# A change to a kernel

A Trainium2 kernel in Tile for eight cores. Each change is traced through the code before it is run; then its result is given, and at the end why.

## The inputs

The reference program's inputs, by name, type and shape, before any split over the cores:

~~~text
L0_attn_inputs: bfloat16 [2, 2048, 1024]
L0_attn_conv_w: bfloat16 [3, 1024, 768]
L0_attn_conv_b: bfloat16 [768]
L0_attn_wq: bfloat16 [256, 16, 64]
L0_attn_bq: bfloat16 [16, 64]
L0_attn_wk: bfloat16 [256, 16, 64]
L0_attn_bk: bfloat16 [16, 64]
L0_attn_wv: bfloat16 [256, 16, 64]
L0_attn_bv: bfloat16 [16, 64]
L0_attn_wo: bfloat16 [16, 64, 256]
L0_attn_bo: bfloat16 [256]
L0_attn_proj_w: bfloat16 [256, 1024]
L0_attn_proj_b: bfloat16 [1024]
L0_ffn_W_base: bfloat16 [1024, 1024]
L0_ffn_b_base: bfloat16 [1024]
L0_ffn_W_gate: bfloat16 [8, 1024]
L0_ffn_W_thr: bfloat16 [1, 1024]
L0_ffn_b_thr: bfloat16 [1]
L0_ffn_A: bfloat16 [8, 16, 1024]
L0_ffn_B: bfloat16 [8, 1024, 16]
~~~

## The kernel

This version passes the check below.

~~~python
import concourse.bass as bass
import concourse.tile as tile
from concourse import mybir
from concourse.replica_groups import PhysicalAddress, logical_to_physical_core_id
from concourse.kernels.custom_comms.operand import get_peer_info
F32 = mybir.dt.float32
BF = mybir.dt.bfloat16
ACT = mybir.ActivationFunctionType
ALU = mybir.AluOpType
AX = mybir.AxisListType
ET = mybir.EngineType
D = 1024
TOK = 512
NB = 4
EPS = 1e-5
def input_shard_spec():
    return {}
def _gather_plan(arm):
    rank = arm.logical % 8
    base = arm.logical - rank
    node = arm.node_id_4
    def pa_of(r):
        return PhysicalAddress.from_phys(logical_to_physical_core_id(base + r, node), node_id=node)
    root = pa_of(0)
    counts = [bin(get_peer_info(pa_of(r), root).peer_dma_mask).count("1") for r in range(1, 8)]
    peer = None if rank == 0 else get_peer_info(arm.pa, root)
    return rank, peer, sum(counts)
class Buf:
    def __init__(self, sch, group, shape, dt):
        self.sch, self.group, self.shape, self.dt = sch, group, shape, dt
        self.users, self.left, self.slot, self.tile, self.end = 0, 0, None, None, 0.0
    def __getitem__(self, i):
        return self.tile[i]
class Op:
    __slots__ = ("eng", "cost", "fn", "deps", "bufs", "prio", "fin", "idx", "kids", "wait")
class Sched:
    XLAT, SLAT, WIN = 0.16, 0.07, 0.12
    def __init__(self, groups):
        self.ops, self.writers, self.readers = [], {}, {}
        self.groups = groups
        self.free = {k: [0.0] * n for k, (_, n) in groups.items()}
        self.t_eng = {}
        self.avail = {}
        self.min_start = 0.0
    def buf(self, group, shape, dt):
        return Buf(self, group, shape, dt)
    def op(self, eng, cost, fn, r=(), w=(), prio=0):
        o = Op()
        o.eng, o.cost, o.fn, o.prio, o.idx, o.fin, o.kids = eng, cost, fn, prio, len(self.ops), None, []
        deps = set()
        for k in r:
            deps.update(self.writers.get(k, ()))
        for k in w:
            deps.update(self.writers.get(k, ()))
            deps.update(self.readers.get(k, ()))
        for k in r:
            self.readers.setdefault(k, []).append(o)
        for k in w:
            if self.readers.get(k):
                self.writers[k] = []
                self.readers[k] = []
            self.writers.setdefault(k, []).append(o)
        deps.discard(o)
        o.deps = list(deps)
        keys = {id(k): k for k in (*r, *w)}.values()
        o.bufs = [k for k in keys if isinstance(k, Buf)]
        for k in o.bufs:
            k.users += 1
        o.wait = max([self.avail.get(k, 0.0) for k in keys if not isinstance(k, Buf)], default=0.0)
        self.ops.append(o)
        return o
    def run(self):
        for o in self.ops:
            for k in o.bufs:
                k.left = k.users
        pend = {o: len(o.deps) for o in self.ops}
        for o in self.ops:
            for d in o.deps:
                d.kids.append(o)
        ready = [o for o in self.ops if not pend[o]]
        left = len(self.ops)
        self.log = []
        while left:
            cand = []
            for o in ready:
                t = max(self.t_eng.get(o.eng, 0.0), o.wait)
                for d in o.deps:
                    t = max(t, d.fin + (self.SLAT if d.eng == o.eng else self.XLAT))
                need = {}
                for k in o.bufs:
                    if k.slot is None:
                        need[k.group] = need.get(k.group, 0) + 1
                for gname, n in need.items():
                    fr = sorted(self.free[gname])
                    t = max(t, fr[n - 1])
                if t < 1e8:
                    cand.append((t, o))
            assert cand, "no op can be placed"
            tmin = min(c[0] for c in cand)
            t, o = min((c for c in cand if c[0] <= tmin + self.WIN), key=lambda c: (c[1].prio, c[0], c[1].idx))
            for k in o.bufs:
                if k.slot is None:
                    fr = self.free[k.group]
                    i = min(range(len(fr)), key=lambda j: fr[j])
                    fr[i] = 1e9
                    k.slot = i
                    k.tile = self.groups[k.group][0](i, k.shape, k.dt)
            o.fin = t + o.cost
            self.t_eng[o.eng] = o.fin
            self.log.append((t, o))
            o.fn()
            for k in o.bufs:
                k.left -= 1
                k.end = max(k.end, o.fin)
                if not k.left:
                    self.free[k.group][k.slot] = k.end + self.XLAT
            ready.remove(o)
            left -= 1
            for c in o.kids:
                pend[c] -= 1
                if not pend[c]:
                    ready.append(c)
def kernel(tc, ins, outs):
    nc = tc.nc
    out = outs[0]
    g = {k.replace("L0_attn_", "").replace("L0_ffn_", "f_"): v for k, v in ins.items()}
    xflat = g["inputs"].rearrange("n l d -> (n l) d")
    oflat = out.rearrange("n l d -> (n l) d")
    from contextlib import ExitStack
    with ExitStack() as es:
        W = es.enter_context(tc.sbuf_pool(name="w", bufs=1))
        PS = es.enter_context(tc.psum_pool(name="ps", bufs=1))
        mid_pool, early = ExitStack(), ExitStack()
        M = mid_pool.enter_context(tc.sbuf_pool(name="mid", bufs=1, side="right"))
        A = early.enter_context(tc.sbuf_pool(name="early", bufs=1, side="right"))
        st = {}
        def psum(i, shape, dt):
            return PS.tile(shape, dt, name=f"bank{i}", tag=f"b{i}")
        def rot(nm):
            return lambda i, shape, dt: st["S2"].tile(shape, dt, name=f"{nm}{i}", tag=f"{nm}{i}")
        groups = {"ps": (psum, 8)}
        for nm, n in (
            ("sm", 1), ("PT", 3), ("nmT", 2), ("O", 2), ("OT", 2), ("o2T", 2), ("z", 3), ("junk", 1), ("x1", 2),
            ("x1T", 4), ("hwT", 4), ("hw", 2), ("y", 3), ("col", 24), ("c8", 12), ("st", 1),
        ):
            groups[nm] = (rot(nm), n)
        groups["nmb"] = (lambda i, shape, dt: nmbs[i], 3)
        block_groups = [nm for nm in groups if nm not in ("ps", "nmb")]
        for nm, n in (("tmp", 2), ("T", 4)):
            groups[nm] = ((lambda nm: lambda i, shape, dt: A.tile(shape, dt, name=f"{nm}{i}", tag=f"{nm}{i}")
                           if nm == "T" else M.tile(shape, dt, name=f"{nm}{i}", tag=f"{nm}{i}"))(nm), n)
        sch = Sched(groups)
        for nm in block_groups:
            sch.free[nm] = [1e9] * len(sch.free[nm])
        xall = W.tile([128, NB, D], BF, name="xall")
        xt = [xall[:, b, :] for b in range(NB)]
        halo = A.tile([2, D], BF, name="halo")
        cw = [A.tile([128, 3, 768], BF, name=f"cw{i}") for i in range(8)]
        wqkv = [W.tile([128, 2, 1024], BF, name=n) for n in ("wq", "wk", "wv")]
        wo = W.tile([128, 8, 256], BF, name="wo")
        pw = W.tile([128, 2, 1024], BF, name="pw")
        a_n = M.tile([128, 128], BF, name="a_n")
        g_n = M.tile([9, 128], BF, name="g_n")
        b_n = M.tile([128, 8, 16], BF, name="b_n")
        wb = M.tile([128, D], BF, name="wb")
        mine = M.tile([128, 1296], BF, name="mine")
        wall = W.tile([128, 8, 1296], BF, name="wall")
        brow = A.tile([32, 128], BF, name="brow")
        bias = W.tile([128, 32], F32, name="bias")
        bq8 = W.tile([128, 8], F32, name="bq8")
        pb = M.tile([128, D], BF, name="pb")
        bb = W.tile([128, D], BF, name="bb")
        bthr_b = W.tile([128, 1], BF, name="bthr_b")
        bthr = W.tile([128, 1], F32, name="bthr")
        ident = W.tile([128, 128], BF, name="ident")
        mhalf = W.tile([128, 1], F32, name="mhalf")
        mask = W.tile([128, 128], F32, name="mask")
        EO = A.tile([128, 8, 520], BF, name="EO")
        perm = A.tile([128, 2, 64], BF, name="perm")
        V1 = A.tile([128, 8, 256], BF, name="V1")
        V4 = A.tile([128, 8, 256], BF, name="V4")
        V2 = M.tile([128, 8, 256], BF, name="V2")
        V3 = M.tile([128, 8, 256], BF, name="V3")
        U = [M.tile([128, 2, 768], BF, name=f"U{i}") for i in range(8)]
        AD = M.tile([128, 3, 2, 2, 2, 128], F32, name="AD")
        cT = [M.tile([128, 6, 256], BF, name=f"cT{h}") for h in range(2)]
        QT = [W.tile([128, 8, 256], BF, name=f"QT{h}") for h in range(2)]
        KT = [W.tile([128, 8, 256], BF, name=f"KT{h}") for h in range(2)]
        V = [W.tile([128, 16, 65], BF, name=f"V{b}") for b in range(NB)]
        sel = W.tile([128, 8, 128], BF, name="sel")
        nmbs = [W.tile([128, 128], BF, name=f"nmb{i}") for i in range(3)]
        bvb = W.tile([128, 8], BF, name="bvb")
        bo2 = W.tile([128, 2], F32, name="bo2")
        order = tc.manual_schedule(engines={ET.SP, ET.Activation, ET.PE, ET.DVE, ET.Pool})
        order.__enter__()
        warm = W.tile([128, 512], BF, name="warm")
        nc.vector.memset(warm[:], 0.0)
        nc.vector.memset(halo[:], 0.0)
        cwr = g["conv_w"].rearrange("t (c p) o -> p c t o", p=128)
        nc.sync.dma_start(out=cw[0][:, 0, :], in_=cwr[:, 0, 0, :])
        pid = nc.partition_id()
        def load_x(c):
            nc.sync.dma_start(
                out=xall[:, :, c * 256 : (c + 1) * 256],
                in_=xflat[bass.ds(pid * TOK, TOK), c * 256 : (c + 1) * 256].rearrange("(b p) d -> p b d", p=128),
            )
        load_x(0)
        nc.scalar.dma_start(
            out=halo[0:1, :], in_=xflat[bass.ds(((pid + 7) & 7) * TOK + TOK - 1, 1), :],
            cond=(pid & 3) != 0,
        )
        nc.scalar.dma_start(
            out=halo[1:2, :], in_=xflat[bass.ds(((pid + 1) & 7) * TOK, 1), :],
            cond=(pid & 3) != 3,
        )
        nc.sync.dma_start(out=cw[0][:, 2, :], in_=cwr[:, 0, 2, :])
        for dc in range(1, 8):
            nc.sync.dma_start(out=cw[dc][:, 0:3:2, :], in_=cwr[:, dc, 0:3:2, :])
            if dc < 4:
                load_x(dc)
        for dc in range(8):
            nc.sync.dma_start(out=cw[dc][:, 1, :], in_=cwr[:, dc, 1, :])
        nc.gpsimd.memset(ident[:], 1.0)
        nc.gpsimd.affine_select(
            out=ident[:], in_=ident[:], pattern=[[-1, 128]], base=0, channel_multiplier=1,
            compare_op=ALU.is_equal, fill=0.0,
        )
        nc.gpsimd.memset(perm[:], 1.0)
        nc.gpsimd.affine_select(
            out=perm[:], in_=perm[:], pattern=[[-1, 2], [-2, 64]], base=0, channel_multiplier=1,
            compare_op=ALU.is_equal, fill=0.0,
        )
        for t in nmbs:
            nc.gpsimd.memset(t[:], 0.0)
        for t in V:
            nc.gpsimd.memset(t[:, :, 64:65], 1.0)
        nc.vector.tensor_tensor(
            out=sel[:], in0=ident[:, 0:8].unsqueeze(2).to_broadcast([128, 8, 128]),
            in1=ident[:, 64:72].unsqueeze(2).to_broadcast([128, 8, 128]), op=ALU.add,
        )
        nc.gpsimd.memset(mask[:], 0.0)
        nc.gpsimd.memset(mhalf[:], -0.5)
        nc.gpsimd.affine_select(
            out=mask[:], in_=mask[:], pattern=[[-1, 128]], base=0, channel_multiplier=1,
            compare_op=ALU.is_ge, fill=-1.0e9,
        )
        r0 = 0
        for nm, ap, n in (
            ("conv_b", g["conv_b"].rearrange("(c p) -> c p", p=128), 6),
            ("bq", g["bq"].rearrange("(c h) e -> c (h e)", h=2), 8),
            ("bk", g["bk"].rearrange("(c h) e -> c (h e)", h=2), 8),
            ("bv", g["bv"].rearrange("(c h) e -> c (h e)", h=2), 8),
            ("bo", g["bo"].rearrange("(c p) -> c p", p=128), 2),
        ):
            nc.gpsimd.dma_start(out=brow[r0 : r0 + n, :], in_=ap)
            r0 += n
        nc.gpsimd.dma_start(out=bthr_b[:], in_=g["f_b_thr"][:].partition_broadcast(128))
        for w, nm in zip(wqkv, ("wq", "wk", "wv")):
            nc.sync.dma_start(out=w[:], in_=g[nm].rearrange("(c p) h e -> p c (h e)", p=128))
        nc.sync.dma_start(out=pb[:], in_=g["proj_b"][:].partition_broadcast(128))
        nc.sync.dma_start(out=wb[:], in_=g["f_W_base"][bass.ds(pid * 128, 128), :])
        nc.sync.dma_start(out=a_n[:], in_=g["f_A"].rearrange("e r d -> (e r) d")[:, bass.ds(pid * 128, 128)])
        nc.sync.dma_start(out=g_n[0:8, :], in_=g["f_W_gate"][:, bass.ds(pid * 128, 128)])
        nc.sync.dma_start(out=g_n[8:9, :], in_=g["f_W_thr"][:, bass.ds(pid * 128, 128)])
        nc.sync.dma_start(
            out=b_n[:], in_=g["f_B"][:, bass.ds(pid * 128, 128), :].rearrange("e p r -> p e r")
        )
        nc.sync.dma_start(out=wo[:], in_=g["wo"].rearrange("(c h) e w -> (h e) c w", h=2))
        nc.sync.dma_start(out=pw[:], in_=g["proj_w"].rearrange("(c p) d -> p c d", p=128))
        nc.sync.dma_start(out=bb[:], in_=g["f_b_base"][:].partition_broadcast(128))
        pwarm = psum(7, [128, 512], F32)
        for i in range(9):
            nc.tensor.matmul(pwarm[:], lhsT=warm[:, 0:128], rhs=warm[:], start=True, stop=True)
        conv_b, bk_c, bv_c, bo_c = bias[:, 0:6], bias[:, 14:22], bias[:, 22:30], bias[:, 30:32]
        def PEop(cols, fn, r=(), w=(), prio=0):
            return sch.op("PE", cols * 0.514e-3 + 0.01, fn, r, w, prio)
        def DV(n, fn, r=(), w=(), prio=0, fixed=0.066, rate=1.042e-3):
            return sch.op("DVE", n * rate + fixed, fn, r, w, prio)
        def AC(n, fn, r=(), w=(), prio=0, fixed=0.06):
            return sch.op("ACT", n * 0.833e-3 + fixed, fn, r, w, prio)
        def PL(cost, fn, r=(), w=(), prio=0):
            return sch.op("POOL", cost, fn, r, w, prio)
        def evac(i, dst, src, n, r, w, prio):
            if i % 2:
                AC(n, lambda: nc.scalar.copy(dst(), src()), r, w, prio)
            else:
                DV(n, lambda: nc.vector.tensor_copy(dst(), src()), r, w, prio)
        bank = lambda shape, dt=F32: sch.buf("ps", shape, dt)
        col = lambda: sch.buf("col", [128, 1], F32)
        col8 = lambda dt=F32: sch.buf("c8", [128, 8], dt)
        t = 2.1
        for key, cost in (
            (("cwa", 0), 0.6), (("xc", 0), 0.8), (("cw", 0), 0.6), (("cw", 1), 1.2), (("xc", 1), 0.8),
            (("cw", 2), 1.2), (("xc", 2), 0.8), (("cw", 3), 1.2), (("xc", 3), 0.8),
            *((("cw", i), 1.2) for i in range(4, 8)), *((("cw1", i), 0.6) for i in range(8)),
            (("wqkv", 0), 1.59), (("wqkv", 1), 1.59), (("wqkv", 2), 1.59), ("pb", 0.8), ("wb", 0.8), ("b_n", 0.8),
            ("wo", 1.59), ("pw", 1.59), ("bb", 0.8),
        ):
            t += cost
            sch.avail[key] = t
        sch.avail.update({"halo": 6.0, "brow": 17.0})
        def edges():
            ph = bank([128, 8, 2], BF)
            def tr():
                for dc in range(8):
                    nc.tensor.transpose(ph[:, dc, :], halo[:, dc * 128 : (dc + 1) * 128], ident[0:2, 0:2])
            PEop(200, tr, ["halo"], [ph], -1)
            def cp():
                nc.vector.tensor_copy(EO[:, :, 259:260], ph[:, :, 0:1])
                nc.vector.tensor_copy(EO[:, :, 256:257], ph[:, :, 1:2])
            DV(80, cp, [ph], ["edge"], -1)
        def xpose():
            for q in range(4):
                pt = bank([128, 2, 2, NB, 64], BF)
                for i in range(2):
                    dc = 2 * q + i
                    def tr(pt=pt, i=i, dc=dc):
                        for b in range(NB):
                            nc.tensor.transpose(
                                pt[:, i, :, b, :], xt[b][:, dc * 128 : (dc + 1) * 128],
                                perm[:].rearrange("p a b -> p (a b)"),
                            )
                    PEop(512, tr, [("xc", q)] + [("x", b) for b in range(NB)], [pt], q - 10)
                    evac(
                        0 if q == 0 else 1,
                        lambda dc=dc: EO[:, dc, :].rearrange("p (a b) -> p a b", a=2)[:, :, 0:256],
                        lambda pt=pt, i=i: pt[:, i, :, :, :].rearrange("p a b t -> p a (b t)"), TOK, [pt],
                        [("xT", dc)], q - 10,
                    )
                for first in (True, False):
                    for dcs in ((2 * q,), (2 * q + 1,)) if q == 0 and first else ((2 * q, 2 * q + 1),):
                        sl = slice(dcs[0], dcs[-1] + 1)
                        e0, e1, o0, o1 = (EO[:, sl, j : j + 256] for j in (0, 1, 259, 260))
                        for vt, key, a, b, op in (
                            ((V1, "V1", o0, o1, ALU.subtract), (V4, "V4", e1, e0, ALU.subtract)) if first else
                            ((V2, "V2", e0, o1, ALU.add), (V3, "V3", o1, e0, ALU.subtract))
                        ):
                            DV(256 * len(dcs), lambda vt=vt, sl=sl, a=a, b=b, op=op: nc.vector.tensor_tensor(
                                out=vt[:, sl, :], in0=a, in1=b, op=op),
                               [("xT", c) for c in dcs] + (["edge"] if first else []), [(key, c) for c in dcs],
                               (q - 10) if first else q, 0.066, 0.52e-3)
        def filters():
            for dc in range(8):
                T = sch.buf("T", [128, 768], BF)
                PL(1.6, lambda T=T, dc=dc: nc.gpsimd.tensor_tensor(
                    out=T[:], in0=cw[dc][:, 0, :], in1=cw[dc][:, 2, :], op=ALU.add), [("cw", dc)], [T], dc)
                for i, op in ((0, ALU.add), (1, ALU.subtract)):
                    DV(768, lambda T=T, dc=dc, i=i, op=op: nc.vector.tensor_tensor(
                        out=U[dc][:, i, :], in0=T[:], in1=cw[dc][:, 1, :], op=op),
                       [T, ("cw1", dc)], [("U", dc)], dc, 0.066, 0.52e-3)
        def biases():
            pbias = bank([128, 32], BF)
            PEop(64, lambda: nc.tensor.transpose(pbias[:], brow[:], ident[0:32, 0:32]), ["brow"], [pbias])
            def cp():
                nc.vector.tensor_copy(bias[:], pbias[:])
                nc.vector.tensor_scalar(out=bq8[:], in0=bias[:, 6:14], scalar1=0.125, scalar2=None, op0=ALU.mult)
                nc.vector.tensor_scalar(out=bthr[:], in0=bthr_b[:], scalar1=0.5, scalar2=None, op0=ALU.mult)
                nc.vector.tensor_copy(bvb[:], bias[:, 22:30])
            DV(200, cp, [pbias], ["bias"])
        def out_bias():
            p = bank([128, 2])
            def mm():
                for w in range(2):
                    for c in range(8):
                        nc.tensor.matmul(
                            p[:, w : w + 1], lhsT=wo[:, c, w * 128 : (w + 1) * 128], rhs=bvb[:, c : c + 1],
                            start=(c == 0), stop=(c == 7),
                        )
            PEop(1600, mm, ["wo", "bias"], [p], 7)
            DV(2, lambda: nc.vector.tensor_tensor(out=bo2[:], in0=p[:], in1=bo_c, op=ALU.add), [p], ["bo2"], 7)
        def conv_outer():
            p = [bank([128, 2, 256]) for _ in range(6)]
            for dc in range(8):
                def mm(dc=dc, os=range(6), parts=(0, 1)):
                    for o in os:
                        for i in parts:
                            t, vt = ((0, V1), (2, V4))[i]
                            nc.tensor.matmul(
                                p[o][:, i, :], lhsT=cw[dc][:, t, o * 128 : (o + 1) * 128], rhs=vt[:, dc, :],
                                start=(dc == 0 and i == 0), stop=(dc == 7 and i == 1),
                            )
                r = [("cw", dc), ("V1", dc), ("V4", dc)]
                if dc == 0:
                    PEop(6 * 256, lambda mm=mm: mm(parts=[0]), [("cwa", 0), ("V1", 0)], p, -1)
                    PEop(6 * 256, lambda mm=mm: mm(parts=[1]), r, p, -1)
                elif dc < 7:
                    PEop(12 * 256, mm, r, p, -1)
                else:
                    for o in range(6):
                        PEop(2 * 256, lambda mm=mm, o=o: mm(os=[o]), r, [p[o]], -1)
            for o in range(6):
                AC(512, lambda o=o: nc.scalar.activation(
                    AD[:, o // 2, :, :, o % 2, :].rearrange("p i h t -> p (i h) t"),
                    p[o][:].rearrange("p i (h t) -> p (i h) t", h=2), ACT.Identity, bias=conv_b[:, o : o + 1]),
                   [p[o], "bias"], [("AD", o)], 0, 0.14)
        def conv_inner(h, j, prio, eprio):
            p = bank([128, 2, 2, 128])
            for dc in range(8):
                def mm(dc=dc):
                    for o in range(2):
                        for i, vt in enumerate((V2, V3)):
                            oc = (2 * j + o) * 128
                            nc.tensor.matmul(
                                p[:, i, o, :], lhsT=U[dc][:, i, oc : oc + 128],
                                rhs=vt[:, dc, h * 128 : (h + 1) * 128],
                                start=(dc == 0 and o == 0 and i == 0), stop=(dc == 7 and o == 1 and i == 1),
                            )
                PEop(512, mm, [("U", dc), ("V2", dc), ("V3", dc)], [p], prio)
            tmp = sch.buf("tmp", [128, 2, 256], F32)
            def fin():
                nc.vector.scalar_tensor_tensor(
                    out=tmp[:], in0=p[:, 0, :, :].rearrange("p o t -> p (o t)").unsqueeze(1).to_broadcast([128, 2, 256]),
                    scalar=0.5, in1=AD[:, j, :, h, :, :].rearrange("p i o t -> p i (o t)"),
                    op0=ALU.mult, op1=ALU.add,
                )
                for i, sc in ((0, 0.5), (1, -0.5)):
                    nc.vector.scalar_tensor_tensor(
                        out=cT[h][:, 2 * j : 2 * j + 2, i:256:2], in0=p[:, 1, :, :], scalar=sc,
                        in1=tmp[:, i, :].rearrange("p (o t) -> p o t", o=2),
                        op0=ALU.mult, op1=ALU.add,
                    )
            DV(1024, fin, [p, ("AD", 2 * j), ("AD", 2 * j + 1)], [tmp, ("cT", h, 2 * j), ("cT", h, 2 * j + 1)], eprio,
               0.2)
        def qk(h, prio, eprio):
            for c2 in range(4):
                for which in range(2):
                    p = bank([128, 2, 256])
                    def mm(p=p, c2=c2, which=which):
                        for i in range(2):
                            c = 2 * c2 + i
                            for k in range(2):
                                nc.tensor.matmul(
                                    p[:, i, :], lhsT=wqkv[which][:, k, c * 128 : (c + 1) * 128],
                                    rhs=cT[h][:, 2 * which + k, :], start=(k == 0), stop=(k == 1),
                                )
                    PEop(1024, mm, [("wqkv", which), ("cT", h, 2 * which), ("cT", h, 2 * which + 1)], [p], prio)
                    if which == 0:
                        for i in range(2):
                            c = 2 * c2 + i
                            AC(256, lambda p=p, i=i, c=c: nc.scalar.activation(
                                QT[h][:, c, :], p[:, i, :], ACT.Identity, bias=bq8[:, c : c + 1], scale=0.125),
                               [p, "bias"], [("QT", h, c)], eprio, 0.14)
                    elif h:
                        for i in range(2):
                            c = 2 * c2 + i
                            AC(256, lambda p=p, i=i, c=c: nc.scalar.activation(
                                KT[h][:, c, :], p[:, i, :], ACT.Identity, bias=bk_c[:, c : c + 1]),
                               [p, "bias"], [("KT", h, c)], eprio, 0.14)
                    else:
                        DV(512, lambda p=p, c2=c2: nc.vector.tensor_tensor(
                            out=KT[h][:, 2 * c2 : 2 * c2 + 2, :], in0=p[:],
                            in1=bk_c[:, 2 * c2 : 2 * c2 + 2].unsqueeze(2).to_broadcast([128, 2, 256]), op=ALU.add),
                           [p, "bias"], [("KT", h, 2 * c2), ("KT", h, 2 * c2 + 1)], eprio)
        def vproj(h, prio, eprio):
            for b in (2 * h, 2 * h + 1):
                for hf in range(2):
                    p = bank([128, 512])
                    def mm(p=p, b=b, hf=hf):
                        for k in range(2):
                            nc.tensor.matmul(
                                p[:], lhsT=cT[h][:, 4 + k, (b % 2) * 128 : (b % 2 + 1) * 128],
                                rhs=wqkv[2][:, k, hf * 512 : (hf + 1) * 512], start=(k == 0), stop=(k == 1),
                            )
                    PEop(1024, mm, [("wqkv", 2), ("cT", h, 4), ("cT", h, 5)], [p], prio)
                    evac(
                        hf, lambda b=b, hf=hf: V[b][:, hf * 8 : (hf + 1) * 8, 0:64],
                        lambda p=p: p[:].rearrange("p (h e) -> p h e", e=64), 512, [p],
                        [("V", b, hf)], eprio,
                    )
        def add_pb(b):
            PL(2.08, lambda: nc.gpsimd.tensor_tensor(out=xt[b], in0=xt[b], in1=pb[:], op=ALU.add),
               ["pb", ("x", b)], [("x", b)], 30 + b)
        def shared_weights():
            p = bank([128, 8, 128], BF)
            def tr():
                for dc in range(8):
                    nc.tensor.transpose(p[:, dc, :], wb[:, dc * 128 : (dc + 1) * 128], ident[:])
            PEop(1024, tr, ["wb"], [p])
            AC(1024, lambda: nc.scalar.copy(mine[:, 0:1024].rearrange("p (a b) -> p a b", a=8), p[:]), [p], ["mine"])
            p2 = bank([128, 3, 128], BF)
            def tr2():
                nc.tensor.transpose(p2[:, 0, :], b_n[:].rearrange("p e r -> p (e r)"), ident[:])
                nc.tensor.transpose(p2[:, 1, :], a_n[:], ident[:])
                nc.tensor.transpose(p2[:, 2, 0:9], g_n[:], ident[0:9, 0:9])
            PEop(300, tr2, ["b_n"], [p2])
            def cp():
                nc.vector.tensor_scalar(
                    out=mine[:, 1024:1152], in0=p2[:, 0, :], scalar1=2.0, scalar2=None, op0=ALU.mult
                )
                nc.vector.tensor_copy(
                    mine[:, 1152:1289], p2[:].rearrange("p a b -> p (a b)")[:, 128:265]
                )
                nc.vector.memset(mine[:, 1289:1296], 0.0)
            DV(280, cp, [p2], ["mine"], 0, 0.2)
            def share():
                with tc.collective(replica_groups=[list(range(8))], shared_outs=[wall[:]], sems=1) as c0:
                    inc = c0.remote_dma_broadcast_einops(
                        wall[:], mine[:], remote_sem=c0.sems[0], repeat="R p f -> S p R f"
                    )
                    c0.wait_inc(c0.sems[0], inc, acquire=[wall[:]])
            PL(1.5, share, ["mine", ("x", 3)], ["net"], 3)
            sch.op("NET", 14.0, lambda: None, ["net"], ["wall"])
        def wbT(dc, hf):
            return wall[:, 4 * hf : 4 * hf + 4, dc * 128 : (dc + 1) * 128]
        def attention(b, prio):
            h2, tb = b // 2, slice((b % 2) * 128, (b % 2 + 1) * 128)
            OT = sch.buf("OT", [128, 8, 128], BF)
            O = sch.buf("O", [128, 2, 4, 2, 64], BF)
            for hf in range(2):
                s = [bank([128, 4, 128]) for _ in range(2)]
                t = [bank([128, 4, 128]) for _ in range(2)]
                pn = bank([128, 128], BF)
                sm = sch.buf("sm", [128, 8, 128], BF)
                nm = col8()
                nmb, nmT = sch.buf("nmb", None, None), sch.buf("nmT", [128, 128], BF)
                PT = sch.buf("PT", [128, 2, 4, 128], BF)
                def smm(s=s, hf=hf):
                    for i in range(4):
                        c = hf * 4 + i
                        for par in range(2):
                            pr = slice(par * 64, par * 64 + 64)
                            nc.tensor.matmul(
                                s[par][:, i, :], lhsT=QT[h2][pr, c, tb], rhs=KT[h2][pr, c, tb], start=True, stop=True
                            )
                PEop(750, smm, [(n, h2, hf * 4 + i) for i in range(4) for n in ("QT", "KT")], s, prio)
                for par in range(2):
                    def mx(s=s, par=par, sm=sm, nm=nm):
                        for i in range(4):
                            j = par * 4 + i
                            nc.vector.tensor_tensor_reduce(
                                out=sm[:, j, :], in0=s[par][:, i, :], in1=mask[:], scale=-1.0, scalar=3.0e38,
                                op0=ALU.add, op1=ALU.min, accum_out=nm[:, j : j + 1],
                            )
                    DV(4 * 190, mx, [s[par]], [sm, nm], prio, 0.02)
                DV(16, lambda nmb=nmb, nm=nm: nc.vector.tensor_copy(
                    nmb[:].rearrange("p (a b) -> p a b", a=2)[:, :, 0:8],
                    nm[:].unsqueeze(1).to_broadcast([128, 2, 8])), [nm], [nmb], prio - 1)
                PEop(128, lambda pn=pn, nmb=nmb: nc.tensor.transpose(pn[:], nmb[:], ident[:]), [nmb], [pn], prio - 1)
                AC(128, lambda pn=pn, nmT=nmT: nc.scalar.copy(nmT[:], pn[:]), [pn], [nmT], prio - 1)
                def tmm(t=t, nmT=nmT, hf=hf):
                    for i in range(4):
                        c = hf * 4 + i
                        for par in range(2):
                            pr = slice(par * 64, par * 64 + 64)
                            nc.tensor.matmul(
                                t[par][:, i, :], lhsT=KT[h2][pr, c, tb], rhs=QT[h2][pr, c, tb], start=True, stop=False
                            )
                        for par in range(2):
                            pr = slice(par * 64, par * 64 + 64)
                            nc.tensor.matmul(
                                t[par][:, i, :], lhsT=sel[pr, par * 4 + i, :], rhs=nmT[pr, :], start=False, stop=True
                            )
                PEop(1200, tmm, [nmT], t, prio - 1)
                for par in range(2):
                    AC(512, lambda t=t, PT=PT, par=par: nc.scalar.activation(PT[:, par, :, :], t[par][:], ACT.Exp),
                       [t[par]], [PT, (id(PT), par)], prio - 1)
                    PL(0.6, lambda PT=PT, par=par: nc.gpsimd.affine_select(
                        out=PT[:, par, :, :], in_=PT[:, par, :, :], pattern=[[0, 4], [1, 128]], base=0,
                        channel_multiplier=-1, compare_op=ALU.is_ge, fill=0.0),
                       [(id(PT), par)], [(id(PT), par, "m"), (id(PT), par)], prio - 1)
                    sch.ops[-1].bufs.append(PT)
                    PT.users += 1
                    oP = bank([128, 4, 65])
                    def omm(oP=oP, PT=PT, hf=hf, par=par):
                        for i in range(4):
                            nc.tensor.matmul(
                                oP[:, i, :], lhsT=PT[:, par, i, :], rhs=V[b][:, hf * 8 + 2 * i + par, :],
                                start=True, stop=True,
                            )
                    PEop(400, omm, [(id(PT), par, "m"), ("V", b, hf)], [oP], prio - 1)
                    sch.ops[-1].bufs.append(PT)
                    PT.users += 1
                    rd = col8()
                    def norm(oP=oP, rd=rd, hf=hf, par=par):
                        nc.vector.reciprocal(rd[:, 0:4], oP[:, :, 64])
                        nc.vector.tensor_tensor(
                            out=O[:, hf, :, par, :], in0=oP[:, :, 0:64],
                            in1=rd[:, 0:4].unsqueeze(2).to_broadcast([128, 4, 64]), op=ALU.mult,
                        )
                    DV(256, norm, [oP], [rd, O, (id(O), hf)], prio - 1, 0.29)
                pO = bank([128, 4, 128], BF)
                def otr(pO=pO, hf=hf):
                    for i in range(4):
                        nc.tensor.transpose(pO[:, i, :], O[:, hf, i, :, :].rearrange("p a e -> p (a e)"), ident[:])
                PEop(512, otr, [(id(O), hf)], [pO], prio - 1)
                sch.ops[-1].bufs.append(O)
                O.users += 1
                AC(512, lambda pO=pO, hf=hf: nc.scalar.copy(OT[:, hf * 4 : hf * 4 + 4, :], pO[:]), [pO], [OT], prio - 1)
            return OT
        def layernorm(pz, b, dst, dstkey, prio):
            z = sch.buf("z", [128, D], BF)
            junk = sch.buf("junk", [128, D], BF)
            s, nm, mean, var, rstd = sch.buf("c8", [128, 2], F32), col(), col(), col(), col()
            for hf in range(2):
                sl = slice(hf * 512, (hf + 1) * 512)
                DV(512, lambda hf=hf, sl=sl: nc.vector.tensor_tensor_reduce(
                    out=z[:, sl], in0=pz[hf][:], in1=xt[b][:, sl], scale=1.0, scalar=0.0,
                    op0=ALU.add, op1=ALU.add, accum_out=s[:, hf : hf + 1]),
                   [pz[hf], ("x", b)], [z, s], prio)
            DV(1, lambda: nc.vector.tensor_scalar(
                out=nm[:], in0=s[:, 0:1], scalar1=s[:, 1:2], scalar2=-1.0 / 32768, op0=ALU.add, op1=ALU.mult),
               [s], [nm], prio)
            AC(1024, lambda: nc.scalar.activation(
                junk[:], z[:], ACT.Square, bias=nm[:], scale=1.0 / 32, accum_out=var[:]), [z, nm], [junk, var], prio, 0.3)
            PL(0.18, lambda: nc.gpsimd.tensor_scalar(
                out=mean[:], in0=nm[:], scalar1=-32.0, scalar2=None, op0=ALU.mult), [nm], [mean], prio)
            def rs():
                nc.gpsimd.tensor_scalar(out=rstd[:], in0=var[:], scalar1=EPS, scalar2=None, op0=ALU.add)
                nc.gpsimd.tensor_tensor(out=rstd[:], in0=rstd[:], in1=mhalf[:], op=ALU.pow)
            PL(0.8, rs, [var], [rstd], prio)
            DV(1024, lambda: nc.vector.tensor_scalar(
                out=dst[:], in0=z[:], scalar1=mean[:], scalar2=rstd[:], op0=ALU.subtract, op1=ALU.mult),
               [z, mean, rstd], [dstkey], prio, 0.18, 0.27e-3)
        def post_attn(b, OT, prio):
            po = bank([128, 2, 128])
            def wmm():
                for w in range(2):
                    for c in range(8):
                        nc.tensor.matmul(
                            po[:, w, :], lhsT=wo[:, c, w * 128 : (w + 1) * 128], rhs=OT[:, c, :],
                            start=(c == 0), stop=(c == 7),
                        )
            PEop(2048, wmm, ["wo", OT], [po], prio)
            o2T = sch.buf("o2T", [128, 2, 128], BF)
            DV(256, lambda: nc.vector.tensor_tensor(
                out=o2T[:], in0=po[:], in1=bo2[:].unsqueeze(2).to_broadcast([128, 2, 128]), op=ALU.add),
               [po, "bo2"], [o2T], prio)
            pz = [bank([128, 512]) for _ in range(2)]
            def pmm():
                for hf in range(2):
                    for k in range(2):
                        nc.tensor.matmul(
                            pz[hf][:], lhsT=o2T[:, k, :], rhs=pw[:, k, hf * 512 : (hf + 1) * 512],
                            start=(k == 0), stop=(k == 1),
                        )
            PEop(2048, pmm, ["pw", o2T], pz, prio)
            x1 = sch.buf("x1", [128, D], BF)
            layernorm(pz, b, x1, x1, prio)
            PL(2.1, lambda: nc.gpsimd.tensor_tensor(out=xt[b], in0=x1[:], in1=bb[:], op=ALU.add),
               [x1, "bb"], [("x", b)], prio + 40)
            x1T = sch.buf("x1T", [128, 8, 128], BF)
            p = bank([128, 8, 128], BF)
            def tr():
                for dc in range(8):
                    nc.tensor.transpose(p[:, dc, :], x1[:, dc * 128 : (dc + 1) * 128], ident[:])
            PEop(1024, tr, [x1], [p], prio)
            AC(1024, lambda: nc.scalar.copy(x1T[:], p[:]), [p], [x1T], prio)
            return x1T
        def gates(b, x1T, prio):
            ph = bank([128, 137])
            def mm():
                for dc in range(8):
                    nc.tensor.matmul(ph[:], lhsT=x1T[:, dc, :], rhs=wall[:, dc, 1152:1289], start=(dc == 0), stop=(dc == 7))
            PEop(8 * 137, mm, [x1T, "wall"], [ph], prio)
            gm, gs, gr, th, ws = col(), col(), col(), col(), col()
            ge, ad = col8(), col8()
            hw = sch.buf("hw", [128, 8, 16], BF)
            hwT = sch.buf("hwT", [128, 128], BF)
            DV(8, lambda: nc.vector.tensor_reduce(
                out=gm[:], in_=ph[:, 128:136], axis=AX.X, op=ALU.max, negate=True), [ph], [gm], prio)
            def act():
                nc.scalar.activation(th[:], ph[:, 136:137], ACT.Tanh, bias=bthr[:], scale=0.5)
                nc.scalar.activation(ge[:], ph[:, 128:136], ACT.Exp, bias=gm[:], accum_out=gs[:])
            AC(100, act, [ph, gm], [th, ge, gs], prio, 0.35)
            def chain():
                nc.vector.reciprocal(gr[:], gs[:])
                nc.vector.tensor_scalar(
                    out=th[:], in0=th[:], scalar1=0.0625, scalar2=0.0625, op0=ALU.mult, op1=ALU.add
                )
                nc.vector.tensor_scalar(
                    out=ad[:], in0=ge[:], scalar1=gr[:], scalar2=th[:], op0=ALU.mult, op1=ALU.subtract
                )
                nc.vector.tensor_scalar(
                    out=ad[:], in0=ad[:], scalar1=0.0, scalar2=0.0, op0=ALU.max, op1=ALU.add, accum_out=ws[:]
                )
                nc.vector.tensor_scalar(
                    out=ws[:], in0=ws[:], scalar1=0.0, scalar2=ws[:], op0=ALU.is_equal, op1=ALU.add
                )
                nc.vector.reciprocal(ws[:], ws[:])
                nc.vector.scalar_tensor_tensor(
                    out=hw[:], in0=ph[:, 0:128].rearrange("p (e r) -> p e r", e=8), scalar=ws[:],
                    in1=ad[:].unsqueeze(2).to_broadcast([128, 8, 16]), op0=ALU.mult, op1=ALU.mult,
                )
            DV(128, chain, [ph, th, ge, gs], [gr, ad, ws, hw, th], prio, 1.4)
            p2 = bank([128, 128], BF)
            PEop(128, lambda: nc.tensor.transpose(p2[:], hw[:].rearrange("p e r -> p (e r)"), ident[:]),
                 [hw], [p2], prio)
            AC(128, lambda: nc.scalar.copy(hwT[:], p2[:]), [p2], [hwT], prio)
            return hwT
        def ffn(b, x1T, hwT, prio, lprio):
            last = b == NB - 1
            pf = [bank([128, 512]) for _ in range(2)]
            for hf in range(2):
                for dg in range(2):
                    def mm(dg=dg, hf=hf):
                        for dc in range(4 * dg, 4 * dg + 4):
                            nc.tensor.matmul(
                                pf[hf][:], lhsT=x1T[:, dc, :], rhs=wbT(dc, hf), start=(dc == 0), stop=False,
                            )
                    PEop(2048, mm, [x1T, "wall"], [pf[hf]], prio)
                def mmb(hf=hf):
                    nc.tensor.matmul(
                        pf[hf][:], lhsT=hwT[:], rhs=wall[:, hf * 4 : hf * 4 + 4, 1024:1152], start=False,
                        stop=not last,
                    )
                    if last:
                        nc.tensor.matmul(
                            pf[hf][:], lhsT=ident[:], rhs=xt[b][:, hf * 512 : (hf + 1) * 512], start=False, stop=True
                        )
                PEop(1024 if last else 512, mmb, [hwT, "wall"] + ([("x", b)] if last else []), [pf[hf]], prio)
            y = sch.buf("y", [128, D], BF)
            if not last:
                layernorm(pf, b, y, y, lprio)
                return y
            sb, mv, rstd, nb = sch.buf("st", [128, 2, 6], F32), sch.buf("c8", [128, 2], F32), col(), col()
            for hf in range(2):
                DV(512, lambda hf=hf: nc.vector.bn_stats(sb[:, hf, :], pf[hf][:]), [pf[hf]], [sb], lprio)
            DV(12, lambda: nc.vector.bn_aggr(mv[:], sb[:]), [sb], [mv], lprio)
            def rs():
                nc.gpsimd.tensor_scalar(out=rstd[:], in0=mv[:, 1:2], scalar1=EPS, scalar2=None, op0=ALU.add)
                nc.gpsimd.tensor_tensor(out=rstd[:], in0=rstd[:], in1=mhalf[:], op=ALU.pow)
            PL(0.8, rs, [mv], [rstd], lprio)
            DV(1, lambda: nc.vector.tensor_scalar(
                out=nb[:], in0=mv[:, 0:1], scalar1=rstd[:], scalar2=-1.0, op0=ALU.mult, op1=ALU.mult),
               [mv, rstd], [nb], lprio)
            DV(512, lambda: nc.vector.tensor_scalar(
                out=y[:, 0:512], in0=pf[0][:], scalar1=mv[:, 0:1], scalar2=rstd[:], op0=ALU.subtract, op1=ALU.mult),
               [pf[0], mv, rstd, nb], [y], lprio, 0.18)
            AC(512, lambda: nc.scalar.activation(
                y[:, 512:1024], pf[1][:], ACT.Identity, bias=nb[:], scale=rstd[:]), [pf[1], nb, rstd], [y], lprio, 0.2)
            return y
        o8 = oflat.rearrange("(r b p) d -> b p r d", r=8, b=NB)
        def open_blocks():
            early.close()
            st["S2"] = es.enter_context(tc.sbuf_pool(name="s2", bufs=1, reuse_waits="tile"))
            for nm in block_groups:
                sch.free[nm] = [op_blocks.fin] * len(sch.free[nm])
        def open_gather():
            mid_pool.close()
            R = es.enter_context(tc.sbuf_pool(name="recvp", bufs=1, side="right"))
            st["recv"] = R.tile([128, NB, 7, D], BF, name="recv")
            st["cc"] = es.enter_context(
                tc.collective(replica_groups=[list(range(8))], shared_outs=[st["recv"][:]], sems=NB + 1)
            )
        def send(b, y):
            recv, cc = st["recv"], st["cc"]
            cols = [slice(0, 512), slice(512, 1024)] if b == NB - 1 else [slice(0, 1024)]
            nc.sync.dma_start(out=o8[b, :, 0, :], in_=y[:], cond=pid == 0)
            for arm in tc.SwitchCoreId([ET.Pool], n=256):
                rank, peer, total = _gather_plan(arm)
                if rank == 0 and b == 0:
                    cc.wait_entry_barrier(synchronizes=[recv[:]])
                for i, c in enumerate(cols):
                    if rank == 0:
                        cc.wait_inc(cc.sems[b + i], total, acquire=[recv[:, b, :, c]])
                    else:
                        cc.remote_dma(
                            recv[:, b, rank - 1, c], y[:, c], remote_sem=cc.sems[b + i], pid=peer.peer_pid,
                            routing_id=peer.peer_routing_id, dma_engine_mask=peer.peer_dma_mask,
                        )
            for c in cols:
                nc.sync.dma_start(out=o8[b, :, 1:8, c], in_=recv[:, b, :, c], cond=pid == 0)
        PR = dict(
            attn=(-2, -8, -3, 18),
            post=(-9, 38, 2, 35),
            gate=(33, 5, 5, 0),
            ffn=(34, 5, 34, 0),
            ln=(1, 10, 5, 47),
            bc=(28, 28, 43),
            qk=22,
            v=30,
            ev=-1,
        )
        edges()
        xpose()
        biases()
        filters()
        conv_outer()
        users = list(sch.ops)
        for j in range(3):
            conv_inner(0, j, j, 0)
        op_blocks = sch.op("NONE", 0.0, open_blocks)
        op_blocks.deps = users
        qk(0, 2, 0)
        vproj(0, 3, 1)
        for b in range(NB):
            add_pb(b)
        shared_weights()
        out_bias()
        x1T, hwT = [None] * NB, [None] * NB
        for b in range(2):
            x1T[b] = post_attn(b, attention(b, PR["attn"][b]), PR["post"][b])
        for j in range(2):
            conv_inner(1, j, PR["bc"][j], PR["ev"])
        qk(1, PR["qk"], PR["ev"])
        conv_inner(1, 2, PR["bc"][2], PR["ev"])
        vproj(1, PR["v"], PR["ev"])
        early_done = list(sch.ops)
        for b in range(2, 4):
            x1T[b] = post_attn(b, attention(b, PR["attn"][b]), PR["post"][b])
        for b in range(NB):
            hwT[b] = gates(b, x1T[b], PR["gate"][b])
        ys = [ffn(b, x1T[b], hwT[b], PR["ffn"][b], PR["ln"][b]) for b in range(NB)]
        op = PL(0.1, open_gather, [], ["gather"], 0)
        op.deps = [o for o in early_done if o.eng != "POOL"]
        for b in range(NB):
            PL(0.8, lambda b=b: send(b, ys[b]), [ys[b], "gather"], [("sent", b)], 0)
        sch.run()
        order.__exit__(None, None, None)
~~~

## The check

Each version is built for the chip and then run in the instruction-level simulator with its race detector on. The run must end, and the outputs must be finite and agree with the reference within bounds. A version can fail by a data race, a semaphore race, a deadlock, NaN or inf, wrong values, a read of memory that it has not written, or a refusal by the build. The simulator fills memory that was never written with NaN and refuses most reads of bytes that still belong to an earlier tile. Tile gives a tile its slot at its first write; tiles of one tag take their slots in the order in which the code first writes them, while other ready work may be reordered; a deadlock over slots is found when the kernel is built. The race detector takes semaphore waits and drains, with what follows from them, as order. Queue order serves between TensorE's matmuls and transposes, except in the row-tile case below; on another engine it does not order a compute instruction's write after an earlier compute instruction's read, whatever the distance. It also counts as data races, when nothing orders them, two engines on one PSUM bank and 32-partition quadrant, reads included; two matmuls from different row tiles of one tiling mode into one bank and quadrant; and two Pool instructions in which different Q7 cores both read or both write the same 16 partitions, the cores being counted from each operand's start partition. A wait on an engine's compute instruction covers its earlier compute instructions. Most reads of SBUF or PSUM bytes last written under another tensor's name are refused, padding included.

## Change 1, to the kernel above

~~~diff
--- before.py
+++ after.py
@@ -199,12 +199,12 @@
         cwr = g["conv_w"].rearrange("t (c p) o -> p c t o", p=128)
         nc.sync.dma_start(out=cw[0][:, 0, :], in_=cwr[:, 0, 0, :])
         pid = nc.partition_id()
-        def load_x(c):
-            nc.sync.dma_start(
+        def load_x(c, eng=nc.sync):
+            eng.dma_start(
                 out=xall[:, :, c * 256 : (c + 1) * 256],
                 in_=xflat[bass.ds(pid * TOK, TOK), c * 256 : (c + 1) * 256].rearrange("(b p) d -> p b d", p=128),
             )
-        load_x(0)
+        load_x(0, nc.scalar)
         nc.scalar.dma_start(
             out=halo[0:1, :], in_=xflat[bass.ds(((pid + 7) & 7) * TOK + TOK - 1, 1), :],
             cond=(pid & 3) != 0,
@@ -269,7 +269,7 @@
         nc.sync.dma_start(out=pw[:], in_=g["proj_w"].rearrange("(c p) d -> p c d", p=128))
         nc.sync.dma_start(out=bb[:], in_=g["f_b_base"][:].partition_broadcast(128))
         pwarm = psum(7, [128, 512], F32)
-        for i in range(9):
+        for i in range(7):
             nc.tensor.matmul(pwarm[:], lhsT=warm[:, 0:128], rhs=warm[:], start=True, stop=True)
         conv_b, bk_c, bv_c, bo_c = bias[:, 0:6], bias[:, 14:22], bias[:, 22:30], bias[:, 30:32]
         def PEop(cols, fn, r=(), w=(), prio=0):
@@ -298,33 +298,38 @@
         ):
             t += cost
             sch.avail[key] = t
-        sch.avail.update({"halo": 6.0, "brow": 17.0})
+        sch.avail.update({"halo": 4.5, "brow": 17.0})
         def edges():
             ph = bank([128, 8, 2], BF)
             def tr():
                 for dc in range(8):
                     nc.tensor.transpose(ph[:, dc, :], halo[:, dc * 128 : (dc + 1) * 128], ident[0:2, 0:2])
-            PEop(200, tr, ["halo"], [ph], -1)
+            PEop(200, tr, ["halo"], [ph], -20)
             def cp():
                 nc.vector.tensor_copy(EO[:, :, 259:260], ph[:, :, 0:1])
                 nc.vector.tensor_copy(EO[:, :, 256:257], ph[:, :, 1:2])
-            DV(80, cp, [ph], ["edge"], -1)
+            DV(80, cp, [ph], ["edge"], -20)
         def xpose():
             for q in range(4):
-                pt = bank([128, 2, 2, NB, 64], BF)
                 for i in range(2):
                     dc = 2 * q + i
-                    def tr(pt=pt, i=i, dc=dc):
+                    pt = bank([128, 2, NB, 64], BF)
+                    def tr(pt=pt, dc=dc):
+                        if dc < 4:
+                            for b in range(NB):
+                                nc.tensor.transpose(
+                                    pt[:, :, b, :], warm[:, 0:128], perm[:].rearrange("p a b -> p (a b)")
+                                )
                         for b in range(NB):
                             nc.tensor.transpose(
-                                pt[:, i, :, b, :], xt[b][:, dc * 128 : (dc + 1) * 128],
+                                pt[:, :, b, :], xt[b][:, dc * 128 : (dc + 1) * 128],
                                 perm[:].rearrange("p a b -> p (a b)"),
                             )
                     PEop(512, tr, [("xc", q)] + [("x", b) for b in range(NB)], [pt], q - 10)
                     evac(
-                        0 if q == 0 else 1,
+                        0 if dc == 0 else 1,
                         lambda dc=dc: EO[:, dc, :].rearrange("p (a b) -> p a b", a=2)[:, :, 0:256],
-                        lambda pt=pt, i=i: pt[:, i, :, :, :].rearrange("p a b t -> p a (b t)"), TOK, [pt],
+                        lambda pt=pt: pt[:].rearrange("p a b t -> p a (b t)"), TOK, [pt],
                         [("xT", dc)], q - 10,
                     )
                 for first in (True, False):
~~~

### Trace

1. Hunks, in order.
 - `load_x(c, eng=nc.sync)` with `load_x(0, nc.scalar)`: columns 0:256 of `xall` are loaded from the ACT queue, ahead of the two `halo` DMAs. The SP queue keeps chunks 1 to 3.
 - The `pwarm` loop goes from 9 to 7 matmuls on `bank7`.
 - `sch.avail["halo"]` goes from 6.0 to 4.5; `edges` priorities go from -1 to -20 (buffers `halo`, `ph`, `EO` columns 256 and 259).
 - `xpose`: one `[128, 2, NB, 64]` bank per `dc` instead of one `[128, 2, 2, NB, 64]` per `q`; four extra transposes of `warm` for `dc < 4`; the evacuation of `dc` 1 moves from DVE to ACT.

2. The moved load. ACT is an HWDGE issuer, so a plain copy is legal there. `pid` already serves ACT in the `halo` DMAs, and `bass.ds(pid * TOK, TOK)` has the same form. The four `load_x` calls write disjoint columns 0:256, 256:512, 512:768 and 768:1024. The Trainium skill says that DMAs are ordered only by their completion semaphores, so could `tr` at `dc` 0 read `xall` too early? `xt[b]` is a view of the Tile tile `xall`, so the RAW edge is tracked from the DMA whichever queue issues it. The later writers of `xall` (`add_pb`, and `post_attn` on Pool) go through the same tile. The load waits on no earlier write, so it cannot hold up the `halo` DMAs indefinitely; those wait only for the DVE `memset(halo[:], 0.0)`, which comes early.

3. The warm-up loop. `pwarm` is never read; each trip has `start=True, stop=True`. Two fewer trips leave the same tile state, and `bank7` is released after the last matmul.

4. Shapes of the new `pt`. Per partition it is 2 x 4 x 64 x 2 = 1024 bytes, within one 2 KiB bank. A transpose writes `pt[:, :, b, :]`, shape [128, 2, 64]. For b = 0 the element starts are 0 and 256, for b = 3 they are 192 and 448; byte starts are multiples of 128. The skill's rule for 2-byte transposes asks for aligned pairs: unit step, even runs, 4-byte starts. Runs of 64 satisfy it. Four trips over b cover all 512 elements, so the evacuation `pt[:].rearrange("p a b t -> p a (b t)")` reads [128, 2, 256], fully written. Its destination is `EO[:, dc, :]` split into two rows of 260, first 256 of each: the shapes match.

5. The added transposes. Operand `warm[:, 0:128]` is BF, like `pt`, and written by `nc.vector.memset(warm[:], 0.0)` before anything. `perm` is the same second operand as in the real transposes. At `dc` 0 the order is four writes of zeros and four of data, each pair on the same bytes. Does the data win? Both are TensorE instructions of one full-array tiling, and PSUM writes land in issue order. 2-byte transposes never accumulate, so no stale `has_written` bit adds the zeros in. For `dc` 4 to 7 the warm part is skipped. `tr` binds `pt=pt, dc=dc` as defaults, and the `evac` lambdas do the same, so late binding does not send all trips to the last tile.

6. DVE and ACT on banks. Formerly both `dc` of a `q` shared one bank, with Tile serialising PE's write of one half and an engine's read of the other. Now each `dc` has its own bank, and `dc` 0 (DVE) and `dc` 1 (ACT) read different banks. In `EO`, evacuations write columns 0:256 and 260:516 of their own `dc`; `cp` in `edges` writes 256 and 259. These are disjoint. V1 and V4 (columns 259:515, 260:516, 1:257, 0:256) list `"edge"` and `("xT", c)`, so they are emitted after both; Tile adds the waits across engines.

7. Is the bank count still enough for `Sched.run`? `conv_outer` takes 6 banks at its first op, leaving 2, and these 6 return only after `AC(...)`, which needs `"bias"`, which needs a bank for `pbias`. If `conv_inner(0,0)` and `(0,1)` took both remaining banks before `pbias`, the assertion `no op can be placed` would fire. The earlier `halo` time moves `conv_outer` forward, so the margin has to be recomputed.
 - `xpose` `dc` 0 runs on PE at 3.5 to 3.77, `dc` 1 to about 4.05; DVE evacuates `dc` 0 at about 3.93 to 4.53, ACT `dc` 1 to about 4.7.
 - `edges`: PE 4.5 to 4.61, DVE copy about 4.77 to 4.92. V1 at `dc` 0 ends near 5.2; `conv_outer` starts near 5.36.
 - PE work then: 8 x about 1.59 = 12.7, plus six transposes at 0.273 = 1.6, so an end no earlier than about 19.7.
 - `brow` is available at 17.0; U at `dc` 0 is ready near 16.6 (`("cw1", 0)` at 15.5 plus two DVE ops).
 Between 16.6 and 19.7 PE always has `conv_outer` at priority -1 (its `cw` 7 arrived at 14.9), ahead of `conv_inner` at 0 and `pbias` at 0. At the end both priority-0 ops tie on the engine time, and `idx` prefers `biases`, traced earlier. `pbias` gets its bank first.

8. The two free banks during `xpose`: `dc` 2 and 3 take both near 6.1, are evacuated on ACT and freed; `dc` 6 and 7 do the same after 10.1, long before U exists. No bank is held by something that waits on a later `pt`.

9. Emission order. Each `fn` runs after its dependencies' `fn`, and a tile is made when its first op is placed, after all users of the slot's previous tile. Hence the PE, DVE and ACT orders stay acyclic even when the real `halo` arrival is later than 4.5; PE would only stall. `early.close()` follows `users`, which still includes every op on `perm`, `EO` and `halo`.

10. Later blocks start from a slightly shifted timeline; the weight arrival times are unchanged, and the late schedule cannot be replayed in full by hand. That is the residual risk.

11. Weighing: no fault was found. The riskiest new access is the double write of `pt` by warm and real transposes, closed by TensorE's in-order PSUM writes and the full coverage over `for b in range(NB)`. The forecast is a pass, with a small chance of a bank shortage in the shifted static schedule.

Verdict before the run: it passes the check (chance of passing: 88 in 100).

### Result

The version passed the check.

## Why change 1 passed

A near version deadlocked:

~~~text
concourse.bass_interp.DeadlockException: Deadlock detected!
Tile bank7_282 (needed by I-288, InstMatmult from kernel.py::383) is waiting for a slot of tag 'b7' of pool 'ps' (bufs=1); all of that tag's slots are held by bank7_238.
Tile T0_425 (needed by I-426, InstTensorTensor from kernel.py::350) is waiting for a slot of tag 'T0' (without tag= or offset=, a tile's tag is its name) of pool 'early' (bufs=1); all of that tag's slots are held by T0_262.
If the tiles on a line above must be live at the same time, raise bufs= for their tag or give some of them another tag.
[cut]
~~~

From that version to this one:

~~~diff
--- before.py
+++ after.py
@@ -317,7 +317,7 @@
                     def tr(pt=pt, dc=dc):
                         if dc < 4:
-                            for _ in range(2):
-                                nc.tensor.matmul(
-                                    pwarm[:, 0:256], lhsT=warm[:, 0:128], rhs=warm[:, 0:256], start=True, stop=True
+                            for b in range(NB):
+                                nc.tensor.transpose(
+                                    pt[:, :, b, :], warm[:, 0:128], perm[:].rearrange("p a b -> p (a b)")
                                 )
                         for b in range(NB):
~~~

The easiest place to break is bank 7. `pwarm = psum(7, [128, 512], F32)` is made outside the scheduler, so `Sched.free["ps"]` shows slot 7 free from time 0. Every access to `pwarm` must therefore be emitted before the scheduler's first tile in slot 7 is written. Here the last access is trip 7 of `for i in range(7)`, ahead of `sch.run()`, and the warm transposes write `pt[:, :, b, :]`, a bank the scheduler owns.

In the near version `tr` wrote `pwarm[:, 0:256]` for `dc < 4`. By the code's times, `dc` 0, `dc` 1 and `ph` take slots 0 to 2. `conv_outer` claims six banks near 5.35, slot 7 among them, while `dc` 2 and 3 wait for 6.1. In the manual order on PE, the first write of the new bank 7 tile then precedes later matmuls into the old one.

The message fits: `bank7_282`, needed by InstMatmult I-288, waits for a slot held by `bank7_238`. Line 383, counted on from the hunk headers, is the matmul in `conv_outer`, so `bank7_282` is one of its six banks; the only tile made in slot 7 before it is `pwarm`. The `T0_425` line is likely a consequence.

The rule, from the code and the message: with one slot per tag, the old tile's last use must precede the new tile's first write in the fixed order.

On a chip. No chip run of this version is shown, and a pass in the simulator leaves that open.

The trace in hindsight. The forecast was right. Steps 3 and 5 decided it: `pwarm` ends with its loop, and the added transposes go to `pt`. Step 9 argues slot order from the scheduler's own users and never notes that `pwarm` is not one of them, so the nearest risk is closed only by implication. The times in step 7, recounted, hold: V1 ends near 5.19, `("cw", 7)` arrives at 14.9, U at `dc` 0 is ready near 16.6, and PE is busy to at least 19.7. Step 7 is false where it says that `conv_outer` stands ahead on PE all the way from 16.6 to 19.7 and that `pbias` gets its bank first. `conv_outer` at `dc` 5 ends near 16.74, and its next op must wait `SLAT` more, to 16.81. The Pool add for `T` at `dc` 4 can start at 16.66, so the window of `WIN` closes at 16.78. Within it `conv_inner(0, 0)` at 16.74 has the lowest priority number, and it takes one of the two free banks before `pbias`. The conclusion survives because `pbias` at priority 0 comes before `conv_inner(0, 1)` at priority 1, and so gets the other bank. The last sentence of step 8 holds only for the two free banks: `conv_outer` keeps its six while it waits for V1 of `dc` 2 to 7, and so for later `pt` tiles. The simulator pass settles the bank-shortage doubt of steps 7 and 10 for this build; step 10 rested on a late schedule that was not replayed.

To carry over. When filler work is added to ops that a hand-written scheduler places, check that it writes only buffers the scheduler accounts for. Where an engine's order is fixed, as PE's is here, a tile made outside the scheduler in a one-slot tag must have its last use on that engine before that engine first writes the scheduler's first tile in that slot.
